# A change to a kernel

A Trainium2 kernel in Tile. Each change is traced through the code before it is run; then its result is given, and at the end why.

## The inputs

From the reference program:

~~~python
kernel_name = 'mk_adaln_d2_jaxref_r8_c41b63'
~~~

The reference program's inputs, by name, type and shape:

~~~text
L0_attn_x: float32 [8, 512, 128]
L0_attn_Wq: float32 [128, 128]
L0_attn_bq: float32 [128]
L0_attn_Aq: float32 [8, 128]
L0_attn_Bq: float32 [128, 8]
L0_attn_Wk: float32 [128, 128]
L0_attn_bk: float32 [128]
L0_attn_Ak: float32 [8, 128]
L0_attn_Bk: float32 [128, 8]
L0_attn_Wv: float32 [128, 128]
L0_attn_bv: float32 [128]
L0_attn_Av: float32 [8, 128]
L0_attn_Bv: float32 [128, 8]
L0_attn_Wo: float32 [128, 128]
L0_attn_bo: float32 [128]
L0_attn_Ao: float32 [8, 128]
L0_attn_Bo: float32 [128, 8]
L0_ffn_w_router: float32 [8, 128]
L0_ffn_W1: float32 [8, 512, 128]
L0_ffn_b1: float32 [8, 512]
L0_ffn_W2: float32 [8, 128, 512]
L0_ffn_b2: float32 [8, 128]
L0_ffn_Ws1: float32 [512, 128]
L0_ffn_bs1: float32 [512]
L0_ffn_Ws2: float32 [128, 512]
L0_ffn_bs2: float32 [128]
L0_c: float32 [8, 128]
L0_wmod: float32 [128, 768]
L1_attn_conv_w: float32 [128, 1, 4]
L1_attn_conv_b: float32 [128]
L1_attn_Win: float32 [128, 80]
L1_attn_b_in: float32 [80]
L1_attn_Wout: float32 [16, 128]
L1_attn_b_out: float32 [128]
L1_attn_A_log: float32 [16]
L1_ffn_dw_kernel: float32 [128, 1, 3]
L1_ffn_dw_bias: float32 [128]
L1_ffn_pw_w: float32 [128, 128]
L1_ffn_pw_b: float32 [128]
L1_ffn_router_w: float32 [8, 128]
L1_ffn_router_b: float32 [8]
L1_ffn_expert_w: float32 [8, 128, 128]
L1_ffn_expert_b: float32 [8, 128]
L1_ffn_out_w: float32 [128, 128]
L1_ffn_out_b: float32 [128]
L1_ffn_norm_w: float32 [128]
L1_ffn_ff_down_w: float32 [32, 128]
L1_ffn_ff_down_b: float32 [32]
L1_ffn_ff_up_w: float32 [128, 32]
L1_ffn_ff_up_b: float32 [128]
L1_c: float32 [8, 128]
L1_wmod: float32 [128, 768]
~~~

## The kernel

This version passes the check below. Parts that the changes do not touch are left out, as marked.

~~~python
import math
from contextlib import ExitStack
import concourse.bass as bass
import concourse.tile as tile
from concourse import mybir
from concourse.masks import make_identity
from concourse._compat import with_exitstack
from concourse.bass import IndirectOffsetOnAxis
FP = mybir.dt.float32
I32 = mybir.dt.int32
U32 = mybir.dt.uint32
AF = mybir.ActivationFunctionType
# ... lines 13 to 15 left out
B, S, D = 8, 512, 128
P = 128
NC4 = S // P
NT = B * NC4
NE, NF = 8, 4
HD = 8
QSCALE = 1.0 / math.sqrt(HD)
# ... lines 23 to 44 left out
        self.engine, self.pin = engine, pin
# ... lines 46 to 55 left out
    lora: bass.AP,
    wmod: bass.AP,
    wrout: bass.AP,
    w1t: bass.AP,
    w2t: bass.AP,
    b2: bass.AP,
    win: bass.AP,
    ssm: bass.AP,
    l1w: bass.AP,
    rb: bass.AP,
    fdt: bass.AP,
    fut: bass.AP,
    fdb: bass.AP,
    out: bass.AP,
):
    nc = tc.nc
    pin = tc.keep_in_program_order
    V, A, G, Q = (InOrder(e, pin) for e in (nc.vector, nc.scalar, nc.gpsimd, nc.sync))
    T = nc.tensor
    const = ctx.enter_context(tc.tile_pool(name="const", bufs=1))
    stat = ctx.enter_context(tc.tile_pool(name="stat", bufs=4))
    def ct(shape, name):
        return const.tile(shape, FP, tag=name, name=name)
    pc = ct([P, NCOLS], "pc")
    Q.dma_start(out=pc, in_=pcols)
    xs = [ct([P, NC4, D], f"x{b}") for b in range(B)]
    def load_x(b):
        Q.dma_start(out=xs[b], in_=x_in[b].rearrange("(c p) d -> p c d", p=P))
    load_x(0)
    ident = ct([P, P], "ident")
    make_identity(nc, ident)
    wrout_sb = ct([P, 2, NE], "wrout_sb")
    b2_sb = ct([NE + 1, D], "b2_sb")
    ws1 = ct([P, NF * P], "ws1")
    ws2 = ct([P, NF, D], "ws2")
    win_sb = ct([P, 80], "win_sb")
    ssm_sb = ct([16, 6 + D], "ssm_sb")
    l1w_sb = ct([P, 10, D], "l1w_sb")
    rb_sb = ct([P, NE], "rb_sb")
    fdt_sb = ct([P, 32], "fdt_sb")
    fut_sb = ct([32, D], "fut_sb")
    fdb_sb = ct([32, 1], "fdb_sb")
    def load_later():
        Q.dma_start(out=wrout_sb, in_=wrout)
        Q.dma_start(out=b2_sb[0:NE, :], in_=b2)
        c_bs2 = COLS["bs2"][0]
        Q.dma_start(out=b2_sb[NE : NE + 1, :], in_=pcols[:, c_bs2 : c_bs2 + 1].rearrange("p o -> o p"))
        Q.dma_start(out=ws1, in_=w1t[:, NE, :])
        Q.dma_start(out=ws2, in_=w2t[:, NE, :, :])
        Q.dma_start(out=win_sb, in_=win)
        Q.dma_start(out=ssm_sb, in_=ssm)
        Q.dma_start(out=l1w_sb, in_=l1w)
        Q.dma_start(out=rb_sb, in_=rb.partition_broadcast(P))
        Q.dma_start(out=fdt_sb, in_=fdt)
        Q.dma_start(out=fut_sb, in_=fut)
        Q.dma_start(out=fdb_sb, in_=fdb)
    def col(name, i=0, n=1):
        a = COLS[name][0] + i
        return pc[:, a : a + n]
    tri = ct([P, NE, NE], "tri")
    V.memset(tri, 0.0)
    for e in range(1, NE):
        V.memset(tri[:, e, 0:e], 1.0)
    ones = ct([P, P], "ones")
    V.memset(ones, 1.0)
    before = ct([P, P], "before")
    V.tensor_tensor_scan(before, ones, ident, 0.0, ALU.mult, ALU.add)
    V.tensor_sub(before, before, ident)
    count = ct([P, NBLK[0]], "count")
    V.tensor_tensor_scan(count, ones[:, 0 : NBLK[0]], ones[:, 0 : NBLK[0]], 0.0, ALU.mult, ALU.add)
    V.tensor_scalar(count, count, -1.0, None, ALU.add)
    mhalf = ct([P, NC4], "mhalf")
    V.memset(mhalf, -0.5)
    heads = ident.rearrange("p (j m d) -> p m j d", j=4, m=4, d=HD)
    mask = ct([P, 4], "mask")
    V.tensor_reduce(mask, heads, AX.XY, ALU.add)
    spare = ct([P, 4], "spare")
    V.tensor_reduce(spare, heads[:, :, :, 0], AX.X, ALU.add)
    zero = ct([P, 1], "zero")
    V.memset(zero, 0.0)
# ... lines 136 to 142 stand in the diff
    wqk = ct([P, 4, D], "wqk")
    bqs = ct([P, 1], "bqs")
    boe = ct([P, 1], "boe")
    sc_t = ct([P, 16], "silu_c")
    mod0 = ct([P, 6, B], "mod0")
    mod1 = ct([P, 6, B], "mod1")
    ga_rows = ct([P, B, D], "ga_rows")
    gab_rows = ct([P, B, D], "gab_rows")
    sb_rows = ct([P, B, D], "sb_rows")
    cb_rows = ct([P, B, D], "cb_rows")
    def new_stats(name):
        return ct([P, NT, 2], f"mv_{name}"), ct([P, NT], f"rstd_{name}")
    def stats(xap, mv, b):
        for c in range(NC4):
            st = stat.tile([P, 6], FP, tag="bnst", name="bnst")
            V.bn_stats(st, xap[:, c, :])
            V.bn_aggr(mv[:, b * NC4 + c, :], st)
    def modulate(dst, pt, mod, ks, kc, b):
        A.activation(
            dst,
            pt.rearrange("p c t -> p (c t)"),
            AF.Identity,
            bias=mod[:, ks, b : b + 1],
            scale=mod[:, kc, b : b + 1],
        )
    def folded(out, src):
        lead, n = list(src.shape[1:-1]), src.shape[-1]
        flat_n = math.prod(lead)
        names = "abc"[: len(lead)]
        sizes = dict(zip(names, lead))
        while n > 1:
            n //= 2
            if n > 1:
                dst = stat.tile([P, NC4 * NE * n], FP, tag=f"fold{n}", name=f"fold{n}", bufs=1)[:, 0 : flat_n * n]
                dst = dst.rearrange(f"p ({' '.join(names)} n) -> p {' '.join(names)} n", n=n, **sizes)
            else:
                dst = out.unsqueeze(len(lead) + 1)
            cut = (slice(None),) * (1 + len(lead))
            G.tensor_tensor(dst, src[cut + (slice(0, n),)], src[cut + (slice(n, 2 * n),)], ALU.add)
            src = dst
    def ranks(p, pool, on):
        shape = [P, NC4, NE, NE]
        pj = p.unsqueeze(2).to_broadcast(shape)
        pe = p.unsqueeze(3).to_broadcast(shape)
        gt = pool.tile(shape, FP, tag="rk_gt", name="rk_gt", bufs=1)
        eq = pool.tile(shape, FP, tag="rk_eq", name="rk_eq", bufs=1)
        V.tensor_tensor(gt, pj, pe, ALU.is_gt)
        V.tensor_tensor(eq, pj, pe, ALU.is_equal)
        G.tensor_tensor(eq, eq, tri.unsqueeze(1).to_broadcast(shape), ALU.mult)
        on.tensor_tensor(gt, gt, eq, ALU.add)
        rk = pool.tile([P, NC4, NE], FP, tag="rk", name="rk")
        if on is V:
            V.tensor_reduce(rk, gt, AX.X, ALU.add)
        else:
            folded(rk, gt)
        return rk
    def bc8(t):
        return t.unsqueeze(2).to_broadcast([P, NC4, NE])
    def root_begin(r, var, eps, scale=None, on=None):
        on = on or V
        v = stat.tile([P, NC4], FP, tag="var4", name="var4", bufs=8)
        if scale is None:
            on.tensor_scalar(v, var, eps, None, ALU.add)
        else:
            on.tensor_scalar(v, var, scale, eps, ALU.mult, ALU.add)
        G.tensor_tensor(r, v, mhalf, ALU.pow)
        return v
    def root_end(r, v, on=None):
        on = on or V
        if on is V:
            q = stat.tile([P, NC4], FP, tag="var4", name="q4", bufs=8)
            V.tensor_tensor(q, r, r, ALU.mult)
            V.scalar_tensor_tensor(q, q, -0.5, v, ALU.mult, ALU.mult)
            V.scalar_tensor_tensor(r, q, 1.5, r, ALU.add, ALU.mult)
        else:
            on.tensor_tensor(v, v, r, ALU.mult)
            on.tensor_tensor(v, v, r, ALU.mult)
            on.tensor_scalar(v, v, -0.5, 1.5, ALU.mult, ALU.add)
            on.tensor_tensor(r, r, v, ALU.mult)
    dram = ctx.enter_context(tc.tile_pool(name="rows", bufs=1, space=bass.MemoryType.DRAM))
    x_rows = [dram.tile([NE * CAP[h], D], FP, tag=f"x_rows{h}", name=f"x_rows{h}") for h in range(2)]
    y_rows = [dram.tile([NBLK[h] * BLK, D], FP, tag=f"y_rows{h}", name=f"y_rows{h}") for h in range(2)]
    g_rows = [dram.tile([NE, S], FP, tag=f"g_rows{b}", name=f"g_rows{b}") for b in range(B)]
    m_rows = [dram.tile([B, D], FP, tag=f"m_rows{k}", name=f"m_rows{k}") for k in range(9)]
# ... lines 227 to 233 stand in the diff
    route_cm = tc.tile_pool(name="fr", bufs=2, side="right")
    fr = route_cm.__enter__()
    with tc.tile_pool(name="at", bufs=2) as at, tc.tile_pool(name="sc", bufs=4, space=PSUM) as psc, tc.tile_pool(
        name="mx", bufs=2, space=PSUM
    ) as pmx:
        ate_cm = tc.tile_pool(name="ate", bufs=1)
        ate = ate_cm.__enter__()
        vaugs = []
# ... lines 242 to 248 stand in the diff
        def bank(name):
            return psc.tile([P, NC4, P], FP, tag="sc", name=name)
        def flat(ps):
            return ps.rearrange("p c t -> p (c t)")
        def early(shape, name):
            return ate.tile([shape[0], S], FP, tag="es", name=name, bufs=ES)[:, 0 : shape[1]]
        wq_sb = early([P, S], "wq_sb")
        A.dma_start(out=wq_sb, in_=wqkvo.rearrange("p n d -> p (n d)"))
        lora_sb = [early([8, S], f"lora{i}") for i in range(2)]
        for i in range(2):
            A.dma_start(out=lora_sb[i], in_=lora[:, 4 * i : 4 * i + 4, :].rearrange("r n d -> r (n d)"))
        wmod_sb = []
        for layer in range(2):
            parts = []
            for c0 in range(0, 6 * D, S):
                w = min(S, 6 * D - c0)
                t = early([P, w], f"wmod{layer}")
                Q.dma_start(out=t, in_=wmod[:, layer, c0 : c0 + w])
                parts += [t[:, k * D : (k + 1) * D] for k in range(w // D)]
            wmod_sb.append(parts)
            load_x(layer + 1)
        for b in range(3, B):
            load_x(b)
        load_later()
        def silu_c():
            A.activation(sc_t, col("c0", 0, 16), AF.Silu)
        def modulation(layer, mod):
            pmv = flat(bank("pm0"))
            for k in range(6):
                pin(
                    T.matmul(
                        pmv[:, 8 * k : 8 * k + 8],
                        lhsT=wmod_sb[layer][k],
                        rhs=sc_t[:, 8 * layer : 8 * layer + 8],
                        start=True,
                        stop=True,
                    )
                )
            V.tensor_copy(mod.rearrange("p k b -> p (k b)"), pmv[:, 0:48])
            for k in (1, 4):
                V.tensor_scalar(mod[:, k, :], mod[:, k, :], 1.0, None, ALU.add)
        def clamp(mod, scale):
            for k in (2, 5):
                g = mod[:, k, :]
                mag = stat.tile([P, B], FP, tag="mag", name="mag")
                V.scalar_tensor_tensor(mag, g, -1.0, g, ALU.mult, ALU.max)
                V.tensor_scalar(mag, mag, 0.25, None, ALU.max)
                V.tensor_scalar(g, g, 0.0, 2.0, ALU.is_ge, ALU.mult)
                V.scalar_tensor_tensor(g, g, -1.0, mag, ALU.add, ALU.mult)
            if scale is not None:
                V.tensor_scalar(mod[:, 5, :], mod[:, 5, :], scale, None, ALU.mult)
        def low_rank():
            pl = bank("plr")
            for n in range(4):
                q = slice(n * D, (n + 1) * D)
                pin(T.matmul(pl[:, n, :], lhsT=lora_sb[0][:, q], rhs=lora_sb[1][:, q], start=True, stop=True))
            V.scalar_tensor_tensor(
                wqk.rearrange("p n d -> p (n d)"), flat(pl), LORA_SCALE, wq_sb, ALU.mult, ALU.add
            )
            V.tensor_scalar(bqs, col("bq"), QSCALE, None, ALU.mult)
        gab = ct([P, B], "gab")
        def out_bias():
            pe = bank("pe0")
            pin(T.matmul(pe[:, 0, 0:1], lhsT=wqk[:, 3, :], rhs=col("bv"), start=True, stop=True))
            V.tensor_add(boe, pe[:, 0, 0:1], col("bo"))
            V.tensor_scalar(gab, mod0[:, 2, :], boe, None, ALU.mult)
        def mod_rows(src, n):
            pg = bank("prow")
            pin(T.matmul(pg[0:B, 0, :], lhsT=src, rhs=ident, start=True, stop=True))
            row = early([B, D], "mrow")
            A.copy(row, pg[0:B, 0, :])
            Q.dma_start(out=m_rows[n], in_=row)
        def mod_rows_in(dst, n):
            Q.dma_start(out=dst, in_=m_rows[n].partition_broadcast(P))
        batch, group, es_of, part_of = {}, {}, {}, {}
        def load_stats(b, c):
            st = stat.tile([P, 6], FP, tag="bnst", name="bnst")
            V.bn_stats(st, xs[b][:, c, :])
            V.bn_aggr(mv1[:, b * NC4 + c, :], st)
        def load_root(b, step=None):
            r = rs1[:, b * NC4 : (b + 1) * NC4]
            if step != 1:
                batch["root"] = root_begin(r, mv1[:, b * NC4 : (b + 1) * NC4, 1], 1e-5, on=V if b == 0 else G)
            if step != 0:
                root_end(r, batch.pop("root"), on=V if b == 0 else G)
        def keep_busy(n):
            ps = bank("idle")
            for _ in range(n):
                pin(T.matmul(ps[:, 0, :], lhsT=ident, rhs=ident, start=True, stop=True))
        def load_batch(b, step):
            if step == 0:
                xh = ate.tile([P, NC4, D], FP, tag="xh", name="xh")
                for c in range(NC4):
                    i = b * NC4 + c
                    (V if b == 0 else G).tensor_scalar(
                        xh[:, c, :], xs[b][:, c, :], mv1[:, i, 0:1], rs1[:, i : i + 1], ALU.subtract, ALU.mult
                    )
                batch[b] = {"xh": xh}
            elif step == 1:
                G.tensor_tensor(xs[b], xs[b], gab_rows[:, b : b + 1, :].to_broadcast([P, NC4, D]), ALU.add)
            else:
                xh = batch[b].pop("xh")
                pt = bank("ptn")
                for c in range(NC4):
                    pin(T.transpose(pt[:, c, :], xh[:, c, :], ident))
                ht = ate.tile([P, S], FP, tag="ht", name="ht")
                modulate(ht, pt, mod0, 0, 1, b)
                batch[b]["ht"] = ht
        def project_batch(b, step):
            d = batch[b]
            if step == 0:
                d["ps"] = ps = pair("pqk")
                for n in range(2):
                    pin(T.matmul(ps[:, n, :], lhsT=wqk[:, n, :], rhs=d["ht"], start=True, stop=True))
                d["q"] = ate.tile([P, S], FP, tag="qf", name="qf", bufs=2)
                A.activation(d["q"], ps[:, 0, :], AF.Identity, bias=bqs, scale=QSCALE)
            else:
                d["k"] = ate.tile([P, S], FP, tag="kf", name="kf", bufs=2)
                A.activation(d["k"], d.pop("ps")[:, 1, :], AF.Identity, bias=col("bk"))
        def values(b):
            ht = batch[b]["ht"]
            ps = bank("pv")
            for c in range(NC4):
                pin(
                    T.matmul(
# ... lines 374 to 395 stand in the diff
                pin(
                    T.matmul(
                        pm[:, i, :],
                        lhsT=qt[r : r + 32, qc * P : (qc + 1) * P],
                        rhs=kt[r : r + 32, :],
                        start=True,
# ... lines 402 to 413 stand in the diff
                r = 32 * j
                pin(
                    T.matmul(
# ... lines 417 to 432 stand in the diff
            out = []
            for i in range(2):
                j = 2 * half + i
                r = 32 * j
                ps = flat(bank("ps"))
                pin(
                    T.matmul(
                        ps, lhsT=kt[r : r + 32, kc * P : (kc + 1) * P], rhs=qt[r : r + 32, :], start=True, stop=True
                    )
                )
                out.append((j, ps))
            return out
        def exps(t, found):
            for j, ps in found:
                es = ate.tile([P, S], FP, tag="es", name="es", bufs=ES)
                A.activation(es, ps, AF.Exp)
                es_of[t, j] = es
        def weigh(g, qc):
            b, m = g // 4, g % 4
            q = slice(P * qc, P * qc + P)
            ps = bank("av")
            for kc in range(NC4):
                for j in range(4):
                    pin(
                        T.matmul(
                            ps[32 * j : 32 * j + 32, 0, :],
                            lhsT=vaugs[b % 2][:, kc, 4 * j + m, :],
                            rhs=es_of[4 * g + kc, j][:, q],
                            start=(kc == 0),
# ... lines 462 to 467 stand in the diff
        def normalise(g):
            b, m = g // 4, g % 4
            part = part_of.pop(g)
            pt = bank("ppt")
            for c in range(NC4):
# ... lines 473 to 483 stand in the diff
            for c in range(NC4):
                pin(T.transpose(pt[:, c, :], o[:, c, :], ident))
            ot = at.tile([P, S], FP, tag="ot", name="ot", bufs=1)
            A.copy(ot, flat(pt))
            wo = at.tile([P, D], FP, tag="wo", name="wo")
            G.tensor_tensor(wo, wqk[:, 3, :], ga_rows[:, b, :], ALU.mult)
            batch[b]["ot"], batch[b]["wo"] = ot, wo
        def out_proj(b):
            d = batch.pop(b)
            py = bank("py")
            for c in range(NC4):
                pin(T.matmul(py[:, c, :], lhsT=d["ot"][:, c * P : (c + 1) * P], rhs=d["wo"], start=True, stop=True))
            V.tensor_add(xs[b], xs[b], py)
        def out_stats(b, c):
            st = stat.tile([P, 6], FP, tag="bnst", name="bnst")
            V.bn_stats(st, xs[b][:, c, :])
            V.bn_aggr(mv2[:, b * NC4 + c, :], st)
        after = {}
# ... lines 502 to 520 stand in the diff
            at_slot(3 + i, lambda src=src, i=i: mod_rows(src, i))
# ... lines 522 to 538 stand in the diff
                at_slot(32 * b + 47 + c, lambda b=b, c=c: out_stats(b, c))
        half = {}
        for h in range(2):
            def kept(shape, name, kind=FP):
                return kp.tile(shape, kind, tag=f"{name}{h}", name=f"{name}{h}")
            half[h] = {
                "probs": kept([P, PC[h], NE], "probs"),
                "gate": kept([P, PC[h], NE + 1], "gate"),
                "which": kept([P, 2, PC[h], NE], "which"),
                "gates": kept([P, 2, PC[h]], "gates"),
                "xrows": kept([P, 2, PC[h]], "xrows"),
                "yrows": kept([P, 2, PC[h]], "yrows", U32),
                "next": kept([P, NE], "next"),
                "shift": kept([P, NE], "shift"),
                "of": kept([P, NBLK[h]], "of", I32),
                "row0": kept([P, NBLK[h]], "row0", I32),
                "bias": kept([P, NBLK[h], NF], "bias"),
                "tok": {},
            }
            V.tensor_scalar(half[h]["next"], count[:, 0:NE], float(CAP[h]), None, ALU.mult)
            G.memset(half[h]["gate"][:, :, NE : NE + 1], 1.0)
        chosen = {}
        def tokens(b, step):
            toks = half[home(b)[0]]["tok"]
            if step == 0:
                r4, m4 = rs2[:, b * NC4 : (b + 1) * NC4], mv2[:, b * NC4 : (b + 1) * NC4, :]
                root_end(r4, root_begin(r4, m4[:, :, 1], 1e-5, on=G), on=G)
                nm = chosen["nm"] = stat.tile([P, NC4], FP, tag="nm", name="nm")
                G.tensor_tensor(nm, m4[:, :, 0], r4, ALU.mult)
                G.tensor_scalar(nm, nm, -1.0, None, ALU.mult)
            elif step <= NC4:
                if step == 1:
                    toks[b] = fr.tile([P, NC4, D], FP, tag="tok", name="tok", bufs=3)
                c = step - 1
                A.activation(
                    toks[b][:, c, :],
                    xs[b][:, c, :],
                    AF.Identity,
                    bias=chosen["nm"][:, c : c + 1],
                    scale=rs2[:, b * NC4 + c : b * NC4 + c + 1],
                )
            else:
                tok = toks[b]
                G.tensor_tensor(tok, tok, cb_rows[:, b : b + 1, :].to_broadcast([P, NC4, D]), ALU.mult)
                G.tensor_tensor(tok, tok, sb_rows[:, b : b + 1, :].to_broadcast([P, NC4, D]), ALU.add)
        def turn(b):
            tok = half[home(b)[0]]["tok"][b]
            pt = bank("ptf")
            for c in range(NC4):
                pin(T.transpose(pt[:, c, :], tok[:, c, :], ident))
            hf = fr.tile([P, S], FP, tag="hf", name="hf", bufs=1)
            A.copy(hf, flat(pt))
            Q.dma_start(out=h_chan[b], in_=hf)
            half[home(b)[0]]["hf"] = hf
        def route(b):
            h, j = home(b)
            hh, i4 = half[h], slice(NC4 * j, NC4 * j + NC4)
            pl = bank("pl")
            for c in range(NC4):
                pin(
                    T.matmul(
                        pl[:, c, 0:NE], lhsT=hh["hf"][:, c * P : (c + 1) * P], rhs=wrout_sb[:, 0, :], start=True, stop=True
                    )
                )
            A.copy(hh["probs"][:, i4, :], pl[:, :, 0:NE])
        def choose(b, step):
            h, j = home(b)
            hh, i4 = half[h], slice(NC4 * j, NC4 * j + NC4)
            pr = hh["probs"][:, i4, :]
            if step == 0:
                mx = stat.tile([P, NC4], FP, tag="mx4", name="mx4")
                V.tensor_reduce(mx, pr, AX.X, ALU.max)
                G.tensor_tensor(pr, pr, bc8(mx), ALU.subtract)
            elif step == 1:
                A.activation(pr, pr, AF.Exp)
            elif step == 2:
                sm = stat.tile([P, NC4], FP, tag="sm4", name="sm4")
                V.tensor_reduce(sm, pr, AX.X, ALU.add)
                V.reciprocal(sm, sm)
                G.tensor_tensor(pr, pr, bc8(sm), ALU.mult)
            elif step == 3:
                chosen["rk"] = ranks(pr, fr, G)
            else:
# ... lines 622 to 629 left out
                G.tensor_tensor(tmp, which, pr.unsqueeze(1).to_broadcast([P, 2, NC4, NE]), ALU.mult)
                folded(hh["gates"][:, :, i4], tmp)
        def place(b, step):
            h, j = home(b)
            hh, i4 = half[h], slice(NC4 * j, NC4 * j + NC4)
            if step == 0:
                sel = chosen[b]
                ps = bank("pcount")
                counts = [ps[:, k, 0 : NC4 * NE] for k in range(2)]
# ... lines 639 to 641 left out
                A.copy(cnt, ps[:, 0:2, 0 : NC4 * NE])
# ... lines 643 to 651 left out
            else:
                inc = chosen.pop("inc")
                tmp = fr.tile([P, 2, NC4, NE], FP, tag="tmp", name="tmp")
                at_e = inc.rearrange("p e c -> p c e").unsqueeze(1).to_broadcast([P, 2, NC4, NE])
# ... lines 656 to 659 left out
        def scatter(b, n):
            h, _ = home(b)
# ... lines 662 to 672 left out
        def table(h, step):
# ... lines 674 to 677 left out
            if step == 0:
                own = stat.tile([P, NE], FP, tag="own", name="own")
                V.scalar_tensor_tensor(own, count[:, 0:NE], -float(CAP[h]), hh["next"], ALU.mult, ALU.add)
                cmp = tt(NE * j, "cmp").rearrange("p (e j) -> p e j", j=j)
                steps = stat.tile([P, CAP[0] // BLK], FP, tag="steps", name="steps")[:, 0:j]
                V.tensor_scalar(steps, count[:, 0:j], float(BLK), None, ALU.mult)
                V.tensor_tensor(
                    cmp,
                    own.unsqueeze(2).to_broadcast([P, NE, j]),
                    steps.unsqueeze(1).to_broadcast([P, NE, j]),
                    ALU.is_gt,
                )
                ends = stat.tile([P, NE], FP, tag="ends", name="ends")
                V.tensor_reduce(ends, cmp, AX.X, ALU.add)
                cmp = tt(NE * NE, "cmp").rearrange("p (e j) -> p e j", j=NE)
                V.tensor_tensor(cmp, ends.unsqueeze(1).to_broadcast([P, NE, NE]), tri, ALU.mult)
                ahead = stat.tile([P, NE], FP, tag="ahead", name="ahead")
# ... lines 695 to 699 left out
            elif step == 1:
                cmb = blocks["cmb"] = tt(n * NE, "cmb").rearrange("p (n e) -> p n e", e=NE)
                V.tensor_tensor(
                    cmb,
                    count[:, 0:n].unsqueeze(2).to_broadcast(shape),
                    blocks.pop("ends").unsqueeze(1).to_broadcast(shape),
# ... lines 706 to 711 left out
                V.tensor_tensor(
                    cmb, of.unsqueeze(2).to_broadcast(shape), count[:, 0:NE].unsqueeze(1).to_broadcast(shape), ALU.is_equal
                )
            elif step == 2:
                wide = tt(n * NE, "wide").rearrange("p (n e) -> p n e", e=NE)
                V.tensor_tensor(wide, blocks["cmb"], hh["shift"].unsqueeze(1).to_broadcast(shape), ALU.mult)
# ... lines 718 to 722 left out
            else:
# ... lines 724 to 726 left out
                G.tensor_tensor(wide, blocks["cmb"], b1[:, f : f + 1, :].to_broadcast(shape), ALU.mult)
                folded(hh["bias"][:, :, f], wide)
        def rows_back(h):
# ... lines 730 to 733 left out
            V.tensor_tensor(
                tmp, hh["which"], hh["shift"].unsqueeze(1).unsqueeze(1).to_broadcast(shape), ALU.mult
            )
            yr = stat.tile([P, 2, PC[0]], FP, tag="yr", name="yr", bufs=1)[:, :, 0 : PC[h]]
            V.tensor_reduce(yr, tmp, AX.X, ALU.add)
            V.tensor_tensor(hh["yrows"], yr, hh["xrows"], ALU.add)
        def fill(h, i, n):
            wide = x_rows[h].rearrange("(p r) d -> p (r d)", p=P).rearrange("p (k s) -> p k s", s=P)
            Q.dma_start(out=wide[:, i : i + n, :], in_=zeros.unsqueeze(1).to_broadcast([P, n, P]))
        fills = [(h, i) for h in range(2) for i in range(0, NE * CAP[h] * D // P // P, 16)]
        for k, (h, i) in enumerate(fills):
            at_slot(14 + 2 * k, lambda h=h, i=i: fill(h, i, 16))
# ... lines 746 to 750 left out
        for b in range(B - 1):
            for (do, *args), s in zip(steps, soon if b == PB[0] - 1 else when_slot):
                at_slot(32 * b + s, lambda do=do, b=b, args=args: do(b, *args))
        for i in range(TABLE):
            at_slot(32 * PB[0] + (45, 47, 49, 59, 60, 62, 63)[i], lambda i=i: table(0, i))
        def slot(s):
            t, half_ = s // 2, s % 2
            u = t + LEAD
# ... lines 759 to 777 left out
        def routed(h, i):
# ... lines 779 to 803 left out
            def turn_in(it):
                ps = bank("pxt")
                for c in range(2):
                    pin(T.transpose(ps[:, c, :], it["xg"][:, c, :], ident))
                it["x"] = fw.tile([P, BLK], FP, tag="xt", name="xt", bufs=3)
                V.tensor_copy(it["x"], flat(ps)[:, 0:BLK])
            def leave(it, py):
                yb = fw.tile([P, 2, D], FP, tag="yb", name="yb", bufs=3)
                A.copy(yb, py[:, 0:2, :])
# ... lines 813 to 825 left out
        def everyone(b, i):
# ... lines 827 to 834 left out
            def turn_in(it):
                pg = bank("pgt")
                c0 = NC4 * j + 2 * i
                for c in range(2):
                    pin(T.transpose(pg[0 : NE + 1, c, :], hh["gate"][:, c0 + c, :], ident))
                it["gt"] = fw.tile([NE + 1, BLK], FP, tag="gt", name="gt", bufs=4)
                V.tensor_copy(it["gt"], flat(pg)[0 : NE + 1, 0:BLK])
# ... lines 842 to 853 left out
            def leave(it, py):
                if i == 0:
                    shared[b] = lt([P, NC4, D], "sh", bufs=B)
                A.copy(shared[b][:, 2 * i : 2 * i + 2, :], py[:, 0:2, :])
# ... lines 858 to 868 left out
        def up(it):
# ... lines 870 to 873 left out
            for f in range(NF):
                A.activation(it["hid"][:, f, :], ph[:, f, :], AF.Gelu_apprx_tanh, bias=it["bias"](f))
# ... lines 876 to 905 left out
        def combine(b, step):
# ... lines 907 to 919 left out
            else:
                gathered.pop(b)
                V.tensor_tensor(acc, acc, sb_rows[:, b : b + 1, :].to_broadcast([P, NC4, D]), ALU.mult)
                V.tensor_tensor(xs[b], xs[b], acc, ALU.add)
        def two_stats(b, mv, i):
            for c in (2 * i, 2 * i + 1):
                st = stat.tile([P, 6], FP, tag="bnst", name="bnst")
# ... lines 927 to 929 left out
        def rows_out(src, n):
            pg = bank("prow")
            pin(T.matmul(pg[0:B, 0, :], lhsT=src, rhs=ident, start=True, stop=True))
            row = lt([P, S], "mrow", tag="gt1", bufs=2)[0:B, 0:D]
            A.copy(row, pg[0:B, 0, :])
            Q.dma_start(out=m_rows[n], in_=row)
        def rows_in(dst, n):
            for k, d in enumerate(dst):
                w = B // len(dst)
                Q.dma_start(out=d, in_=m_rows[n][w * k : w * k + w, :].partition_broadcast(P))
        def scaled_rows(k, c, n):
            g = stat.tile([P, B], FP, tag="mag", name="gcol")
            V.tensor_scalar(g, mod1[:, k, :], col(c), None, ALU.mult)
            rows_out(g, n)
        def states_1():
            rep = lt([16, 8, 16], "rep")
            V.tensor_copy(rep, ident[0:16, 0:16].unsqueeze(1).to_broadcast([16, 8, 16]))
            pr = flat(bank("prep"))
# ... lines 948 to 955 left out
            V.tensor_reduce(hm, ident.rearrange("p (s h n) -> p h s n", h=2, n=16), AX.XY, ALU.add)
# ... lines 957 to 972 left out
        def states_2():
            sr = k1["sr"]
            an = k1["an"] = lt([P, 1], "an")
            A.activation(an, sr[:, 0:1], AF.Exp)
# ... lines 977 to 987 left out
        def pointwise():
# ... lines 989 to 991 left out
            pp = flat(bank("ppb"))
# ... lines 993 to 998 left out
        def centre(b, mv, rs, v):
            r = rs[:, b4(b)]
            root_end(r, v)
            nm = stat.tile([P, NC4], FP, tag="nm", name="nm")
            V.scalar_tensor_tensor(nm, mv[:, b4(b), 0], -1.0, r, ALU.mult, ALU.mult)
            xh = lt([P, NC4, D], "xh", bufs=2)
            for c in range(NC4):
                A.activation(
# ... lines 1007 to 1009 left out
        def channels(b, xh, ks, kc, lead, tail):
# ... lines 1011 to 1015 left out
            pt = bank("ptn")
            for c in range(NC4):
                pin(T.transpose(pt[:, c, :], xh[:, c, :], ident))
            modulate(hq[:, lead : lead + S], pt, mod1, ks, kc, b)
            return hq
        GROUPS = ((0, 1, 2, 3), (4, 5), (6, 7))
        def place_in_group(b):
            h = next(h for h, g in enumerate(GROUPS) if b in g)
# ... lines 1024 to 1029 left out
        def ssm_bias(b):
            G.tensor_tensor(xs[b], xs[b], gab_rows[:, b : b + 1, :].to_broadcast([P, NC4, D]), ALU.add)
# ... lines 1032 to 1047 left out
        def ssm_project(h, s):
# ... lines 1049 to 1051 left out
            ps = flat(bank("pj"))
            for i in range(2):
                xc = held.pop(("xc", GROUPS[h][2 * s + i]))
                for k in range(3):
                    pin(
                        T.matmul(
                            ps[32 * k : 32 * k + 32, :],
# ... lines 1059 to 1064 left out
            for k, name in enumerate(("dl", "bi", "ci")):
                A.copy(held[name][32 * s : 32 * s + 32, :], ps[32 * k : 32 * k + 32, :])
# ... lines 1067 to 1071 left out
        def chain_1(h, step):
# ... lines 1073 to 1077 left out
            else:
                u = held["u"]
                A.activation(u, u, AF.Exp)
                A.activation(u, u, AF.Ln, bias=ones[0 : 16 * len(GROUPS[h]), 0:1])
        def chain_2(h, step):
# ... lines 1083 to 1091 left out
            else:
                A.activation(chained(h, "ab"), dl, AF.Exp, scale=of_states(h, "an"))
# ... lines 1094 to 1105 left out
        def out_weights(h):
            for b in GROUPS[h]:
                _, r, i = place_in_group(b)
                wo = held["wo", b] = lt([P, D], "wo1", bufs=4)
                G.tensor_tensor(wo[r, :], k1["wop"][r, i, :], ga_rows[r, b, :], ALU.mult)
        def ssm_out(b):
            _, r, _ = place_in_group(b)
# ... lines 1113 to 1126 left out
        def ffn_bias(b):
            G.tensor_tensor(xs[b], xs[b], cb_rows[:, b : b + 1, :].to_broadcast([P, NC4, D]), ALU.add)
        def ffn_channels(b):
            held["hq", b] = channels(b, held.pop(("xh", b)), 3, 4, 2, 0)
        def ffn_pointwise(b):
            hq = held.pop(("hq", b))
            pw = flat(bank("pw"))
            for t in range(3):
                pin(T.matmul(pw, lhsT=k1["pwk"][:, t, :], rhs=hq[:, t : t + S], start=(t == 0), stop=(t == 2)))
            x1 = flat(lt([P, NC4, D], "x1", tag="sh", bufs=B))
            sl = lt([P, S], "sl", tag="xc", bufs=2)
            if b in GROUPS[0]:
                th = lt([P, S], "th", tag="gt1", bufs=2)
                A.activation(th, pw, AF.Tanh, bias=k1["pwb2"], scale=0.5)
                V.tensor_scalar(sl, pw, k1["pwb"], 0.5, ALU.add, ALU.mult)
                V.scalar_tensor_tensor(sl, th, 1.0, sl, ALU.add, ALU.mult)
            else:
                A.activation(sl, pw, AF.Silu, bias=k1["pwb"])
            G.tensor_tensor(x1, hq[:, 2 : S + 2], sl, ALU.add)
            x1s[b] = x1
        def ffn_logits(b):
# ... lines 1148 to 1155 left out
            lg = stat.tile([P, NC4, NE], FP, tag="prob", name="lg")
            V.tensor_tensor(lg, pl[:, :, 0:NE], rb_sb.unsqueeze(1).to_broadcast([P, NC4, NE]), ALU.add)
            ffn[b] = {"lg": lg}
        def ffn_ranks(b):
            lg = ffn[b]["lg"]
            shape = [P, NC4, NE, NE]
            pj, pe = lg.unsqueeze(2).to_broadcast(shape), lg.unsqueeze(3).to_broadcast(shape)
# ... lines 1163 to 1165 left out
            G.tensor_tensor(eq, eq, tri.unsqueeze(1).to_broadcast(shape), ALU.mult)
            V.tensor_tensor(gt, pj, pe, ALU.is_gt)
        def ffn_chosen(b):
# ... lines 1169 to 1175 left out
            sm = stat.tile([P, NC4], FP, tag="sm4", name="sm4")
            V.tensor_reduce(sm, z, AX.X, ALU.add)
            V.scalar_tensor_tensor(z, lg, 2.0, bc8(sm), ALU.mult, ALU.subtract)
        def ffn_tanh(b):
            A.activation(ffn[b]["z"], ffn[b]["z"], AF.Tanh, scale=0.5)
        def ffn_gates(b):
# ... lines 1182 to 1184 left out
            gate = f["gate"] = stat.tile([P, NC4, NE], FP, tag="gate1", name="gate1")
            V.scalar_tensor_tensor(gate, rk, 2.0, z, ALU.is_lt, ALU.mult)
        def ffn_gates_out(b):
            pg = flat(bank("pgt1"))
            for c in range(NC4):
                pin(T.transpose(pg[0:NE, c * P : (c + 1) * P], ffn[b]["gate"][:, c, :], ident))
            gt = lt([NE, S], "gt1", bufs=2)
            A.copy(gt, pg[0:NE, :])
# ... lines 1193 to 1200 left out
        def ffn_residual(b):
            f = ffn[b]
            xb = ek.tile([P, S], FP, tag="x1b", name="x1b", bufs=2)
            A.activation(xb, x1s[b], AF.Identity, bias=col("out_b"))
# ... lines 1205 to 1217 left out
        def expert_in(b, e):
            pe = flat(bank("pe"))
            pin(T.matmul(pe, lhsT=l1w_sb[:, 2 + e, :], rhs=x1s[b], start=True, stop=True))
            ye = ek.tile([P, S], FP, tag="ye", name="ye", bufs=5)
            A.activation(ye, pe, AF.Silu, bias=col("eb", e))
# ... lines 1223 to 1231 left out
        def sum_begin(b):
            f = ffn[b]
            f["r"] = pair("r").rearrange("p a (c d) -> p (a c) d", d=D)[:, 0:NC4, :]
            add_up(b, f.pop("xb"), ident, True, False)
# ... lines 1236 to 1239 left out
        def rms_squares(b):
            f = ffn[b]
            f["ss"] = stat.tile([P, NC4], FP, tag="ss4", name="ss4")
            sq = ek.tile([P, D], FP, tag="sq", name="sq", bufs=1)
            for c in range(NC4):
                A.activation(sq, f["r"][:, c, :], AF.Square, accum_out=f["ss"][:, c : c + 1])
        def rms_root(b):
            f = ffn[b]
            f["rr"] = stat.tile([P, NC4], FP, tag="rr4", name="rr4")
            f["v"] = root_begin(f["rr"], f["ss"], 1e-6, 1.0 / D)
        def rms_scale(b):
# ... lines 1251 to 1253 left out
            for c in range(NC4):
                A.activation(h2[:, c, :], f["r"][:, c, :], AF.Copy, scale=f["rr"][:, c : c + 1])
            f["diag"] = ek.tile([P, D], FP, tag="diag", name="diag", bufs=4)
            G.tensor_scalar(f["diag"], ident, mod1[:, 5, b : b + 1], None, ALU.mult)
            f["up"] = ek.tile([32, D], FP, tag="futg", name="futg", bufs=4)
            G.tensor_tensor(f["up"], fut_sb, mpads[b // 4][0:32, b % 4, :], ALU.mult)
        def rms_turn(b):
            f = ffn[b]
            pt = bank("ph2")
            for c in range(NC4):
                pin(T.transpose(pt[:, c, :], f["h2"][:, c, :], ident))
            f["h2t"] = flat(lt([P, NC4, D], "h2t", tag="sh", bufs=B))
            A.activation(f["h2t"], flat(pt), AF.Copy, scale=col("norm_w"))
        def ff_down(b):
            f = ffn[b]
            pf = flat(bank("pf"))
            pin(T.matmul(pf[0:32, :], lhsT=fdt_sb, rhs=f["h2t"], start=True, stop=True))
            f["ff"] = ek.tile([32, S], FP, tag="ff", name="ff", bufs=4)
            A.activation(f["ff"], pf[0:32, :], AF.Gelu, bias=fdb_sb)
# ... lines 1273 to 1303 left out
        when(6, rows_out, mod1[:, 2, :], 4)
# ... lines 1305 to 1307 left out
        when(12, rows_out, mod1[:, 5, :], 6)
        when(13, rows_out, mod0[:, 5, :], 7)
        when(14, scaled_rows, 5, "ff_up_b", 8)
        when(15, rows_in, mpads[0:2], 6)
# ... lines 1312 to 1364 left out
        for b, ts in enumerate(
# ... lines 1366 to 1419 left out
        for t, i, what in first:
            at_slot(t, lambda i=i, what=what: work[i][what](work[i]))
# ... lines 1422 to 1462 left out
def kernel(**inputs):
# ... lines 1464 to 1483 left out
    arrays = {
# ... lines 1485 to 1487 left out
        "lora": np.stack([q("A" + n) for n in "qkvo"] + [q("B" + n).T for n in "qkvo"], axis=1),
# ... lines 1489 to 1515 left out
~~~

## The check

Each version is built for the chip and then run in the instruction-level simulator with its race detector on. The run must end, and the outputs must be finite and agree with the reference within bounds. A version can fail by a data race, a semaphore race, a deadlock, NaN or inf, wrong values, a read of memory that it has not written, or a refusal by the build. The simulator fills memory that was never written with NaN and refuses most reads of bytes that still belong to an earlier tile. Tile gives a tile its slot at its first write; tiles of one tag take their slots in the order in which the code first writes them, while other ready work may be reordered; a deadlock over slots is found when the kernel is built.

## Change 1, to the kernel above

~~~diff
--- before.py
+++ after.py
@@ -136,7 +136,7 @@
     zeros = ct([P, P], "zeros")
     V.memset(zeros, 0.0)
     mpads = []
-    for m in range(4):
+    for m in range(2):
         mp = ct([P, NC4, P], f"mpad{m}")
         G.memset(mp, 0.0)
         mpads.append(mp)
@@ -227,7 +227,7 @@
     h_chan = [dram.tile([P, S], FP, tag=f"h_chan{b}", name=f"h_chan{b}") for b in range(B)]
     mv1, rs1 = new_stats("l0a")
     mv2, rs2 = new_stats("l0f")
-    LEAD = 6
+    LEAD = 10
     STEPS = 4 * 4 * B
     ES = 28
     kp = ctx.enter_context(tc.tile_pool(name="kp", bufs=1, side="right"))
@@ -242,7 +242,8 @@
         for i in range(2):
             va = ate.tile([P, NC4, 16, 32], FP, tag=f"vaug{i}", name=f"vaug{i}")
             G.memset(va, 0.0)
-            G.memset(va[:, :, :, HD], 1.0)
+            for e in range(2):
+                G.memset(va.rearrange("p c (n e) r -> p c n e r", e=2)[:, :, :, e, 16 * e + HD], 1.0)
             vaugs.append(va)
         def pair(name):
             return pmx.tile([P, 2, S], FP, tag="mx", name=name)
@@ -374,22 +375,23 @@
                         ps[:, c, :], lhsT=ht[:, c * P : (c + 1) * P], rhs=wqk[:, 2, :], start=True, stop=True
                     )
                 )
-            A.copy(
-                vaugs[b % 2].rearrange("p c h r -> p (c h) r")[:, :, 0:HD],
-                flat(ps).rearrange("p (c d) -> p c d", d=HD),
-            )
+            for e in range(2):
+                A.copy(
+                    vaugs[b % 2].rearrange("p c (n e) r -> p (c n) e r", e=2)[:, :, e, 16 * e : 16 * e + HD],
+                    flat(ps).rearrange("p (n e d) -> p n e d", e=2, d=HD)[:, :, e, :],
+                )
         def split(g):
             b, m = g // 4, g % 4
-            sp = (m + 1) % 4
-            qt = ate.tile([P, S], FP, tag="qt", name="qt", bufs=3)
-            kt = ate.tile([P, S], FP, tag="kt", name="kt", bufs=3)
+            sp = (m + 2) % 4
+            qt = ate.tile([P, S], FP, tag="qt", name="qt", bufs=4)
+            kt = ate.tile([P, S], FP, tag="kt", name="kt", bufs=4)
             (V if g == 0 else G).tensor_scalar(qt, batch[b]["q"], mask[:, m : m + 1], zero, ALU.mult, ALU.add)
             G.tensor_scalar(kt, batch[b]["k"], mask[:, m : m + 1], spare[:, sp : sp + 1], ALU.mult, ALU.add)
             group[g] = (qt, kt)
         def maxima(u, half):
             g, qc = u // 4, u % 4
             qt, kt = group[g]
-            r0 = HD * ((g + 1) % 4)
+            r0 = HD * ((g + 2) % 4)
             pm = pair("pm")
             for i in range(2):
                 r = 32 * (2 * half + i)
@@ -402,12 +404,12 @@
                         stop=True,
                     )
                 )
-            mp = mpads[g % 4][:, qc, :].rearrange("p (j r) -> p j r", r=32)
+            mp = mpads[g // 2 % 2][:, qc, :].rearrange("p (j r) -> p j r", r=32)
             return lambda: V.tensor_reduce(mp[:, 2 * half : 2 * half + 2, r0], pm, AX.X, ALU.max)
         def maxima_first(u):
             g, qc = u // 4, u % 4
             qt, kt = group[g]
-            r0 = HD * ((g + 1) % 4)
+            r0 = HD * ((g + 2) % 4)
             pm = pair("pm")
             banks = [pm[:, 0, :], pm[:, 1, :], flat(bank("pm")), flat(bank("pm"))]
             for j, ps in enumerate(banks):
@@ -417,16 +419,17 @@
                         ps, lhsT=qt[r : r + 32, qc * P : (qc + 1) * P], rhs=kt[r : r + 32, :], start=True, stop=True
                     )
                 )
-            mp = mpads[g % 4][:, qc, :].rearrange("p (j r) -> p j r", r=32)
+            mp = mpads[g // 2 % 2][:, qc, :].rearrange("p (j r) -> p j r", r=32)
             V.tensor_reduce(mp[:, 0:2, r0], pm, AX.X, ALU.max)
             for j in (2, 3):
                 V.tensor_reduce(mp[:, j : j + 1, r0], banks[j], AX.X, ALU.max)
         def max_done(g):
-            qt, _ = group[g]
             pt = bank("pmt")
             for c in range(NC4):
-                pin(T.transpose(pt[:, c, :], mpads[g % 4][:, c, :], ident))
-            V.scalar_tensor_tensor(qt, flat(pt), -1.0, qt, ALU.mult, ALU.add)
+                pin(T.transpose(pt[:, c, :], mpads[g // 2 % 2][:, c, :], ident))
+            for k in range(2):
+                qt, _ = group[g + k]
+                V.scalar_tensor_tensor(qt, flat(pt), -1.0, qt, ALU.mult, ALU.add)
         def scores(t, half):
             g, kc = t // 4, t % 4
             qt, kt = group[g]
@@ -462,6 +465,10 @@
                             stop=(kc == NC4 - 1),
                         )
                     )
+            if g % 2:
+                part = part_of[g - 1][:, qc, :]
+                V.tensor_tensor(part, part, ps[:, 0, :], ALU.add)
+                return
             if qc == 0:
                 part_of[g] = at.tile([P, NC4, P], FP, tag="part", name="part")
             A.copy(part_of[g][:, qc, :], ps[:, 0, :])
@@ -473,11 +480,11 @@
                 pin(T.transpose(pt[:, c, :], part[:, c, :], ident))
             if m == 0:
                 batch[b]["o"] = at.tile([P, NC4, D], FP, tag="o", name="o", bufs=1)
-            p4 = pt.rearrange("p c (j r) -> p c j r", r=32)
-            rd = stat.tile([P, NC4, 4], FP, tag="rd", name="rd")
+            p4 = pt.rearrange("p c (j e r) -> p (c j) e r", j=4, e=2)
+            rd = stat.tile([P, NC4 * 4, 2], FP, tag="rd", name="rd")
             V.reciprocal(rd, p4[:, :, :, HD])
-            o4 = batch[b]["o"].rearrange("p c (j m d) -> p c j m d", j=4, m=4)[:, :, :, m, :]
-            V.tensor_tensor(o4, p4[:, :, :, 0:HD], rd.unsqueeze(3).to_broadcast([P, NC4, 4, HD]), ALU.mult)
+            o4 = batch[b]["o"].rearrange("p c (j m d) -> p (c j) m d", j=4, m=4)[:, :, m : m + 2, :]
+            V.tensor_tensor(o4, p4[:, :, :, 0:HD], rd.unsqueeze(3).to_broadcast([P, NC4 * 4, 2, HD]), ALU.mult)
         def channels_back(b):
             o = batch[b]["o"]
             pt = bank("pot")
@@ -502,19 +509,20 @@
         def at_slot(s, do):
             after.setdefault(s, []).append(do)
         for g in range(4 * B):
-            at_slot(8 * g - 16, lambda g=g: split(g))
-            at_slot(8 * g - 3, lambda g=g: max_done(g))
+            at_slot(8 * g - 24, lambda g=g: split(g))
+            if g % 2 == 0:
+                at_slot(8 * g - 3, lambda g=g: max_done(g))
+                at_slot(8 * g + 23, lambda g=g: normalise(g))
             for qc in range(NC4):
                 at_slot(8 * g + (9, 11, 12, 13)[qc], lambda g=g, qc=qc: weigh(g, qc))
-            at_slot(8 * g + 15, lambda g=g: normalise(g))
-        at_slot(-42, silu_c)
-        for t, n in ((-41, 9), (-31, 5), (-22, 3), (-16, 8), *((t, 5) for t in range(-11, 0, 2))):
+        at_slot(-50, silu_c)
+        for t, n in ((-49, 9), (-39, 5), (-30, 3), (-24, 8), *((t, 5) for t in range(-19, 0, 2))):
             at_slot(t, lambda n=n: keep_busy(n))
-        at_slot(-34, low_rank)
-        at_slot(-33, lambda: modulation(0, mod0))
+        at_slot(-42, low_rank)
+        at_slot(-41, lambda: modulation(0, mod0))
         at_slot(1, lambda: clamp(mod0, MOE_SCALE))
         at_slot(2, out_bias)
-        at_slot(-9, lambda: modulation(1, mod1))
+        at_slot(-13, lambda: modulation(1, mod1))
         at_slot(6, lambda: clamp(mod1, None))
         rows = ((gab, gab_rows), (mod0[:, 2, :], ga_rows), (mod0[:, 3, :], sb_rows), (mod0[:, 4, :], cb_rows))
         for i, (src, dst) in enumerate(rows):
@@ -522,17 +530,17 @@
             at_slot(8 + i, lambda dst=dst, i=i: mod_rows_in(dst, i))
         for b in range(B):
             for c in range(NC4):
-                at_slot(32 * b - 40 + c, lambda b=b, c=c: load_stats(b, c))
+                at_slot(32 * b - 48 + c, lambda b=b, c=c: load_stats(b, c))
             if b == 0:
-                at_slot(-35, lambda: load_root(0, 0))
-                at_slot(-32, lambda: load_root(0, 1))
+                at_slot(-43, lambda: load_root(0, 0))
+                at_slot(-40, lambda: load_root(0, 1))
             else:
-                at_slot(32 * b - 35, lambda b=b: load_root(b))
-            for i, s in enumerate((-30, 20, -24)):
+                at_slot(32 * b - 43, lambda b=b: load_root(b))
+            for i, s in enumerate((-38, 20, -32)):
                 at_slot(32 * b + s, lambda b=b, i=i: load_batch(b, i))
             for i in range(2):
-                at_slot(32 * b - 18 + i, lambda b=b, i=i: project_batch(b, i))
-            at_slot(32 * b + 2, lambda b=b: values(b))
+                at_slot(32 * b - 26 + i, lambda b=b, i=i: project_batch(b, i))
+            at_slot(32 * b - 4, lambda b=b: values(b))
             at_slot(32 * b + 42, lambda b=b: channels_back(b))
             at_slot(32 * b + 46, lambda b=b: out_proj(b))
             for c in range(NC4):
~~~

### Trace

1. The hunks, in order.
- `mpads`: four const tiles `[P, NC4, P]` become two.
- `LEAD` 6 to 10: `u = t + LEAD` in `slot`.
- `vaug` ones: column 8 of even heads, column 24 of odd heads.
- `values`: one ACT copy becomes two strided ones, into columns 0:8 and 16:24.
- `split`: spare row `(m + 2) % 4`; tags `qt`, `kt` go from 3 to 4 bufs.
- `maxima`, `maxima_first`: `r0` uses `(g + 2) % 4`, pad index is `g // 2 % 2`.
- `max_done`: one transpose set serves `qt` of g and g+1.
- `weigh`: an odd g adds its PSUM bank into `part_of[g - 1]` on VectorE.
- `normalise`: two groups at once; `rd` is `[P, 16, 2]`.
- Slot table: prologue 8 earlier (`modulation(1)` 4 earlier), `values` at 32b-4, `normalise` only for even g at 8g+23.

2. Spare rows. Partition index is 32j + 8m + d. `spare[:, sp]` is 1 at rows 32j + 8sp, and `mask[:, m]` is 1 on rows 8m..8m+7 of each block.
- m=0: sp=2, so `kt` has 1 at row 16; r0=16.
- m=1: sp=3, row 24; r0=24.
- m=2: sp=0, row 0. m=3: sp=1, row 8.

The pad for g=0,1 is 0 and for g=2,3 is 1; for g=4 it is 4//2%2=0. So while the pads take the maxima, pad 0 only holds columns 16 and 24, and pad 1 columns 0 and 8, with zeros from the memset elsewhere.

3. Does the shared subtraction spoil one `qt` with the other's maximum? After `max_done(0)`, `qt` of m=0 holds q in rows 0-7, -max0 at 16, -max1 at 24. Its `kt` is 1 at 16 and 0*k+0 = 0 at 24, so only -max0 enters. For m=1, q sits in rows 8-15, `kt` is 0 at 16 and 1 at 24, so only -max1 enters. For m=2,3 the maxima are in rows 0 and 8, q in 16-31. No q row overlaps. This closes by `spare[:, sp : sp + 1]`.

4. Is every maximum in the pad before `max_done(g)` at slot 8g-3? For group g+1 the last unit is u=4g+7, so t=4g-3, slots 8g-6 and 8g-5. Before the change, the last unit of g was u=4g+3 at t=4g+3-6=4g-3, the same slots. For g=0, u=7 falls at t=-3, slots -6 and -5, ahead of -3. For g=30, u=127, t=117, slots 234-235, and `max_done` is at 237. The body that calls the returned lambdas is left out, but its distance to `max_done` is unchanged. It also follows that `maxima(g+1)` reads `qt` before the subtraction.

5. Pad reuse. Pair g+2 writes the other pad from u=4g+8, t=4g-2, slot 8g-4, one slot before `max_done(g)`; the index differs, so nothing is mixed. The same pad is next written by pair g+4 from slot 8g+12, after the transposes. Later printed uses are `mpads[0:2]` and `mpads[b // 4]` with b ≤ 7, so indices 0 and 1. Lines 1312 to 1364 are left out; the printed consumers of m_rows 7 and 8 are `sb_rows` and `cb_rows`, so no printed line needs index 2 or 3.

6. `split` timing. `split(g)` at 8g-24; first maximum at t=4g-10, slot 8g-20. For g=0: -24 and -20. Its source is written by `project_batch(b)` at 32b-26 and -25, just ahead of 32b-24. The fourth split of b is at 32b, while `qf` has two bufs and b+1 writes at 32b+6 and b+2 at 32b+38. Closed.
Slots of `qt`: `split(g+4)` first writes at 8g+8, and `scores` of g occupies t=4g..4g+3, slots 8g..8g+7. Three bufs with the old lead gave 8(g+3)-16 = 8g+8 too. No allocation comes before its release in program order, so no cycle is visible.

7. Single-buffered `ht`. `ht(b)` is written at 32b-32. The previous batch's last reader is `values(b-1)` at 32b-36. Had `values` stayed at +2, it would have come at 32b-30, after the new first write. The move to -4 closes it. `project_batch(b)` reads `ht` at 32b-26, and `values(b)` at 32b-4 reads `batch[b]["ht"]`, still this batch's tile. `xh` lives from 32b-38 to 32b-32, one batch at a time.

8. `vaug` reuse: `values(b)` writes `vaugs[b % 2]` at 32b-4. The last `weigh` of b-2 is g=4b-5, slot 8g+13 = 32b-27. The first `weigh` of b is at 32b+9. At slot 32b-4 the coinciding `weigh` is g=4b-2, batch b-1, the other buffer. Closed.

9. Layout of `values`. Output `p c (n e) r -> p (c n) e r`: c stride 512, n stride 64, eight n per c, so (c n) is one dimension of 32; the slice is `[P, 32, 8]`. Input `(n e d)` with e=2, d=8 over 512 gives n=32, also `[P, 32, 8]`. Element c=1, head 3: output (c n)=9, e=1; input offset 128+24=152 = 9*16+8. They agree. The memset columns 8 and 24 are outside 0:8 and 16:24, so they survive all batches; the rest stays zero, hence nothing unwritten is read by the matmul.

10. `weigh` for a pair. Head 4j+m has parity m%2, so an even g fills output rows 0-8 of each 32 and leaves 9-31 zero; an odd g fills 16-24. `A.copy` writes `part` entirely for even g at 8g+9..13; the odd group adds at 8g+17..21 to the same qc. The add has one PSUM operand, `ps[:, 0, :]`, and SBUF `part` as input and output, so the PSUM page of the Trainium skill's limit of one PSUM tensor input holds. All four quadrants of the bank are written with `start=(kc == 0)`, each its own quadrant. Does an engine pair race on the bank? Tile orders the matmuls and the VectorE read.

11. `normalise(g)` at 8g+23 pops `part_of[g]`, after the odd group's last `weigh` at 8g+21. The next `part` is first written at 8g+25. The last g=30 gives 263, the old final slot 8*31+15=263. For batch b, m=2 ends at 32b+39, ahead of `channels_back` at 32b+42. `o` is first written at 32b+23 with the earlier batch's read at 32b+10.

12. Its shapes: `p4` is `[P, 16, 2, 16]` with strides 32, 16, 1; `p4[:, :, :, HD]` is the sum at rows 8 and 24, nonzero, so the reciprocal is finite. `o4` is `[P, 16, 2, 8]` from m to m+1; for (c j)=5, c=1, j=1, offset 128+32+8m, matching head 4j+m. Three free dimensions appear as well in `ranks` on VectorE. PSUM is one input, `rd` the other. Closed.

13. Prologue: `load_stats(0)` -48..-45, roots -43 and -40, `xh` -38, `low_rank` -42, `modulation(0)` -41, `modulate` -32, project -26. Each follows its producer. `batch["root"]` of b=1 is at -11, after -40. `modulation(1)` at -13 reads its `es`-tag weights before slot 0. The line that runs the slots from a first value is left out; whether -50 is reached cannot be read here. Both earliest slots give u=-15 (t=-21 with lead 6, t=-25 with lead 10).

14. Space: const loses 2 x 2048 B, `ate` gains 2 x 2048 B per partition; `rd` grows by 64 B in each of four bufs. Growth is small and the total cannot be formed. PSUM pools are unchanged.

15. Weighing: the riskiest new access is `max_done` writing both `qt` tiles, closed by the zero row of `kt` and slots 8g-6/8g-5 before 8g-3; next is `ht`, closed by `values` at 32b-4. No fault shows in printed lines. What remains is the unprinted slot loop and later `mpads` uses. The forecast is a pass.

Verdict before the run: it passes the check (chance of passing: 84 in 100).

### Result

The version passed the check. It also gave the right result on a Trainium2 chip.

## Why change 1 passed

A near version produced NaN or inf:

~~~text
NonfiniteError: dt.float32@ps_718_set:[[512, 128], [1, 512]]_acted has 449 nonfinite elements, 0.68511962890625%
~~~

From that version to this one:

~~~diff
--- before.py
+++ after.py
@@ -383,5 +383,5 @@
         def split(g):
             b, m = g // 4, g % 4
-            sp = (m + 1) % 4
+            sp = (m + 2) % 4
             qt = ate.tile([P, S], FP, tag="qt", name="qt", bufs=4)
             kt = ate.tile([P, S], FP, tag="kt", name="kt", bufs=4)
@@ -392,5 +392,5 @@
             g, qc = u // 4, u % 4
             qt, kt = group[g]
-            r0 = HD * ((g + 1) % 4)
+            r0 = HD * ((g + 2) % 4)
             pm = pair("pm")
             for i in range(2):
@@ -410,5 +410,5 @@
             g, qc = u // 4, u % 4
             qt, kt = group[g]
-            r0 = HD * ((g + 1) % 4)
+            r0 = HD * ((g + 2) % 4)
             pm = pair("pm")
             banks = [pm[:, 0, :], pm[:, 1, :], flat(bank("pm")), flat(bank("pm"))]
~~~

The easiest place to break is `max_done`, which now adds one negated pad to the `qt` of both groups of a pair. The deciding rule comes from the code: a group's maximum must land on a row where the other group has zero `kt` and no q.

With `sp = (m + 2) % 4` and `r0 = HD * ((g + 2) % 4)`, groups m=0,1 hold q in rows 0-15 of each 32 and their maxima in rows 16 and 24; m=2,3 hold q in rows 16-31 and maxima in rows 0 and 8. The partner's maximum therefore meets a zero in `kt`.

The near version differs only in using `+ 1`. There m=0 puts its maximum in row 8, the first q row of m=1, and m=2 puts its own in row 24, the first q row of m=3. `V.scalar_tensor_tensor(qt, flat(pt), -1.0, qt, ...)` then alters that q component, and the nonzero k in `kt` multiplies the error into the score. The subtracted maximum no longer bounds it, so `Exp` overflows. The message fits: 449 nonfinite of 65536 elements (0.685%) in an `_acted` tensor read from a [128, 512] `ps`, likely the `A.activation(es, ps, AF.Exp)` in `exps`. The old kernel used `+ 1` safely because each group had its own pad, `mpads[g % 4]`.

The trace in hindsight. The forecast was right. Step 3 decided it: it tested each partner's maximum against both q rows and `kt` rows, which is what the near version violates; step 2 supplied the row numbers. Step 5 is false where it says "the printed consumers of m_rows 7 and 8 are `sb_rows` and `cb_rows`": no printed line reads `m_rows[7]` or `m_rows[8]`; only the writes with 7 and 8 are printed. Its claim about the later use of the pads thus rested on left-out lines, and step 13 on the unprinted slot loop. The pass settles both doubts for this version, together with the space left uncounted in step 14.

To carry over. When two groups begin to share one padded correction that is added to both operands, check that each group's correction row falls where the other group has a zero multiplier and no data of its own.
